# A change to a kernel

A Trainium2 kernel in Tile. Each change is traced through the code before it is run; then its result is given, and at the end why.

## The inputs

From the reference program:

~~~python
kernel_name = 'mk_conv_preact_d2_conv_nhwc32_4b165c'
def setup_inputs(seed: int = 0):
    np.random.seed(seed)
    _w = jnp.asarray
    def _rec_inputs():
        import jax
        import jax.numpy as jnp
        _gk = jax.random.key(seed)
        x = -0.0002928 + 1 * jax.random.normal(jax.random.fold_in(_gk, 1), (16, 256, 32, 32), jnp.float32)
        return x
    x = _rec_inputs()
    def _L0_conv_setup():
        import jax, jax.numpy as jnp
        import numpy as np
        B, C, W, H = (16, 256, 32, 32)
        HEADS = 4
        key = jax.random.key(seed)
        ks = jax.random.split(key, 9)
        d = C // HEADS
        return {'x': jax.random.normal(ks[0], (B, C, W, H), jnp.float32), 'Wq': jax.random.normal(ks[1], (C, C), jnp.float32) * 0.05, 'bq': jax.random.normal(ks[2], (C,), jnp.float32) * 0.05, 'Wk': jax.random.normal(ks[3], (C, C), jnp.float32) * 0.05, 'bk': jax.random.normal(ks[4], (C,), jnp.float32) * 0.05, 'Wv': jax.random.normal(ks[5], (C, C), jnp.float32) * 0.05, 'bv': jax.random.normal(ks[6], (C,), jnp.float32) * 0.05, 'rel_h': jax.random.normal(ks[7], (1, HEADS, d, 1, H), jnp.float32), 'rel_w': jax.random.normal(ks[8], (1, HEADS, d, W, 1), jnp.float32)}
    _L0_conv_all = _L0_conv_setup()
    _L0_conv_in = {k: v for k, v in _L0_conv_all.items() if k in ('Wq', 'bq', 'Wk', 'bk', 'Wv', 'bv', 'rel_h', 'rel_w', )}
    del _L0_conv_all
    def _L1_conv_setup():
        import jax, jax.numpy as jnp
        import numpy as np
        B, C, W, H = (16, 256, 32, 32)
        HEADS = 4
        key = jax.random.key(seed)
        ks = jax.random.split(key, 9)
        d = C // HEADS
        return {'x': jax.random.normal(ks[0], (B, C, W, H), jnp.float32), 'Wq': jax.random.normal(ks[1], (C, C), jnp.float32) * 0.05, 'bq': jax.random.normal(ks[2], (C,), jnp.float32) * 0.05, 'Wk': jax.random.normal(ks[3], (C, C), jnp.float32) * 0.05, 'bk': jax.random.normal(ks[4], (C,), jnp.float32) * 0.05, 'Wv': jax.random.normal(ks[5], (C, C), jnp.float32) * 0.05, 'bv': jax.random.normal(ks[6], (C,), jnp.float32) * 0.05, 'rel_h': jax.random.normal(ks[7], (1, HEADS, d, 1, H), jnp.float32), 'rel_w': jax.random.normal(ks[8], (1, HEADS, d, W, 1), jnp.float32)}
    _L1_conv_all = _L1_conv_setup()
    _L1_conv_in = {k: v for k, v in _L1_conv_all.items() if k in ('Wq', 'bq', 'Wk', 'bk', 'Wv', 'bv', 'rel_h', 'rel_w', )}
    del _L1_conv_all
    return {
        "x": x,
        "L0_conv_Wq": _L0_conv_in["Wq"],
        "L0_conv_bq": _L0_conv_in["bq"],
        "L0_conv_Wk": _L0_conv_in["Wk"],
        "L0_conv_bk": _L0_conv_in["bk"],
        "L0_conv_Wv": _L0_conv_in["Wv"],
        "L0_conv_bv": _L0_conv_in["bv"],
        "L0_conv_rel_h": _L0_conv_in["rel_h"],
        "L0_conv_rel_w": _L0_conv_in["rel_w"],
        "L1_conv_Wq": _L1_conv_in["Wq"],
        "L1_conv_bq": _L1_conv_in["bq"],
        "L1_conv_Wk": _L1_conv_in["Wk"],
        "L1_conv_bk": _L1_conv_in["bk"],
        "L1_conv_Wv": _L1_conv_in["Wv"],
        "L1_conv_bv": _L1_conv_in["bv"],
        "L1_conv_rel_h": _L1_conv_in["rel_h"],
        "L1_conv_rel_w": _L1_conv_in["rel_w"],
    }
~~~

## The kernel

This version passes the check below.

~~~python
from contextlib import ExitStack
from itertools import chain
import concourse.bass as bass
import concourse.tile as tile
from concourse import mybir
from concourse.masks import make_identity
from concourse._compat import with_exitstack
F32 = mybir.dt.float32
F32R = mybir.dt.float32r
I32 = mybir.dt.int32
AF = mybir.ActivationFunctionType
ALU = mybir.AluOpType
AX = mybir.AxisListType
SYNC = mybir.DependencyInfo(mybir.DependencyClass.Sync, mybir.DependencyReason.DATA)
P = 128
HALF = 512
G = 16
EPS = 1e-5
SHIFT = 36.0
DEN_LO = 1e-22
DEN_HI = 1e24
class Shape:
    def __init__(self, x, layers):
        self.B, self.C, self.W, self.H = x.shape
        self.N = self.W * self.H
        self.NL = len(layers)
        self.HEADS = layers[0]["rel_h"].shape[1]
        self.D = self.C // self.HEADS
        self.CC = self.C // P
        self.NT = self.N // P
        self.NH = self.N // HALF
        self.GT = self.H // G
        self.COUNT = self.C * self.W * self.GT
        assert (self.D, self.CC, self.NT, self.NH, self.NL) == (64, 2, 8, 2, 2)
def flat(ap):
    return ap.rearrange("p w h -> p (w h)")
def rows(t, h):
    return t.rearrange("p c (w h) -> p (c w) h", h=h)
@with_exitstack
def fast_path(ctx, tc, sh, x, layers, out, W, den_all, token, good, flag):
    nc = tc.nc
    B, C, H, N, CC, NT, NH, D, GT = (
        sh.B, sh.C, sh.H, sh.N, sh.CC, sh.NT, sh.NH, sh.D, sh.GT
    )
    NL = sh.NL
    Q = NT // 2
    XH = HALF // H
    xpool = ctx.enter_context(tc.tile_pool(name="xpool", bufs=5))
    gnpool = ctx.enter_context(tc.tile_pool(name="gnpool", bufs=2))
    small = ctx.enter_context(tc.tile_pool(name="small", bufs=2))
    kqpool = ctx.enter_context(tc.tile_pool(name="kqpool", bufs=2))
    vpool = ctx.enter_context(tc.tile_pool(name="vpool", bufs=2))
    ppool = ctx.enter_context(tc.tile_pool(name="ppool", bufs=12))
    apool = ctx.enter_context(tc.tile_pool(name="apool", bufs=3))
    spool = ctx.enter_context(tc.tile_pool(name="spool", bufs=2))
    fpool = ctx.enter_context(tc.tile_pool(name="fpool", bufs=2))
    opool = ctx.enter_context(tc.tile_pool(name="opool", bufs=2))
    dpool = ctx.enter_context(tc.tile_pool(name="dpool", bufs=2, space=bass.MemoryType.DRAM))
    ps_s = ctx.enter_context(tc.tile_pool(name="ps_s", bufs=1, space=bass.MemoryType.PSUM))
    xt = {}
    def load_x(b):
        xt[b] = xpool.tile([P, CC, N], F32, tag="x", name=f"x_{b}")
        for cc in range(CC):
            nc.sync.dma_start(xt[b][:, cc, :], flat(x[b, cc * P : (cc + 1) * P]))
    def load_raw(name, parts):
        raw = ppool.tile([P, 2, HALF], F32, tag="p", name=name)
        for a, (l, part) in enumerate(parts):
            nc.sync.dma_start(
                raw[:, a, :].rearrange("p (oc c) -> p oc c", c=C),
                layers[l][part].rearrange("(oc p) c -> p oc c", p=P),
            )
        return raw, parts
    raw_t = {}
    def transposed(tag, raw, parts):
        ps = psum2(tag, raw.name + "_t")
        for a in range(2):
            for cc in range(CC):
                for oc in range(CC):
                    nc.tensor.transpose(
                        ps[:, a, cc * C + oc * P : cc * C + (oc + 1) * P],
                        raw[:, a, oc * C + cc * P : oc * C + (cc + 1) * P],
                        W.ident,
                    )
        for a, which in enumerate(parts):
            raw_t[which] = ps[:, a, :]
    def taken(parts):
        for l, part in parts:
            w = {"Wq": W.wq, "Wk": W.wk, "Wv": W.wv}[part][l]
            nc.scalar.copy(w.rearrange("p a c -> p (a c)"), raw_t.pop((l, part)))
    units = [(b, 0) for b in range(3)]
    for b in range(3, B):
        units += [(b - 3, 1), (b, 0)]
    units += [(b, 1) for b in range(B - 3, B)]
    NU = len(units)
    ks, qs, abt, vts, xns = {}, {}, {}, {}, {}
    def psum2(tag, name):
        return ps_s.tile([P, 2, HALF], F32, tag=tag, name=name)
    QUARTERS = slice(0, D), slice(D, P)
    LO, HI = QUARTERS
    BANKS = ((LO, 0), (HI, 1)), ((LO, 1), (HI, 0))
    def stretches(products):
        done = []
        def word():
            if len(done) == 1:
                done.append(nc.gpsimd.memset(token, 0.0).ins)
                tc.add_manual_dep(done[1], done[0].name, SYNC, reason="first stretch done")
        def of(t):
            if t == 1:
                word()
            for ins in products(t):
                if t == 0:
                    done[:] = [ins.ins]
                elif len(done) == 2:
                    tc.add_manual_dep(ins.ins, done.pop().name, SYNC, reason="second stretch")
        of.word = word
        return of
    reds, negs, sums, rss = {}, {}, {}, {}
    def grouped(t, g):
        return t.rearrange("p c (w g t) -> p g (c w) t", g=G, t=GT)[:, g]
    def of_group(u, g, func, into, **bias):
        junk = small.tile([P, CC * sh.W, GT], F32, tag="junk", name=f"junk_{u}_{g}")
        nc.scalar.activation(
            junk, grouped(xt[units[u][0]], g), func, accum_out=into[:, g : g + 1], **bias
        )
    def norm_sums(u, gs):
        if u not in reds:
            reds[u] = small.tile([P, G], F32, tag="red", name=f"red_{u}")
        for g in gs:
            of_group(u, g, AF.Identity, reds[u])
    def zeroed(tag, name):
        pm = psum2(tag, name)[:, 0, :G]
        nc.vector.memset(pm, 0.0)
        return pm
    def mean_of_rows(pm, red):
        def products(t):
            for c in QUARTERS:
                yield nc.tensor.matmul(
                    pm[c, :], W.avg[QUARTERS[t], :D], red[QUARTERS[t], :],
                    start=False, stop=True, skip_group_check=True,
                )
        return stretches(products)
    def norm_mean(u, pm):
        def out_of_psum():
            negs[u] = small.tile([P, G], F32, tag="neg", name=f"neg_{u}")
            nc.scalar.mul(negs[u], pm, -1.0)
            sums[u] = small.tile([P, G], F32, tag="sum", name=f"sum_{u}")
        return mean_of_rows(pm, reds.pop(u)), out_of_psum
    def norm_squares(u, gs):
        for g in gs:
            of_group(u, g, AF.Square, sums[u], bias=negs[u][:, g : g + 1])
    def norm_var(u, pm):
        def out_of_psum():
            var = small.tile([P, G], F32, tag="var", name=f"var_{u}")
            nc.scalar.activation(var, pm, AF.Identity, bias=W.eps)
            rstd = small.tile([P, G], F32, tag="rstd", name=f"rstd_{u}")
            nc.gpsimd.tensor_tensor(rstd, var, W.mhalf[:, :G], ALU.pow)
            shift = small.tile([P, G], F32, tag="nshift", name=f"nshift_{u}")
            nc.gpsimd.tensor_tensor(shift, negs.pop(u), rstd, ALU.mult)
            rss[u] = (rstd, shift)
            xns[u] = gnpool.tile([P, CC, N], F32, tag="gn", name=f"xn_{u}")
        return mean_of_rows(pm, sums.pop(u)), out_of_psum
    def norm_apply(u, gs):
        rstd, shift = rss[u]
        for g in gs:
            nc.scalar.activation(
                grouped(xns[u], g),
                grouped(xt[units[u][0]], g),
                AF.Identity,
                bias=shift[:, g : g + 1],
                scale=rstd[:, g : g + 1],
            )
    def project(u, pr, which, pk):
        l = units[u][1]
        w, bias = (W.wk, W.bk) if which == "k" else (W.wq, W.bq)
        def products(t):
            for cc in range(CC):
                for rs, nh in BANKS[t]:
                    for h, c in enumerate(QUARTERS):
                        c0 = pr * P + h * D
                        yield nc.tensor.matmul(
                            pk[c, nh, :],
                            w[l][rs, cc, c0 : c0 + D],
                            xns[u][rs, cc, nh * HALF : (nh + 1) * HALF],
                            start=(t == 0 and cc == 0),
                            stop=(t == 1 and cc == CC - 1),
                            skip_group_check=True,
                        )
        def out_of_psum():
            t = kqpool.tile([P, N], F32, tag=which, name=f"{which}_{u}_{pr}")
            nc.scalar.activation(
                t.rearrange("p (a n) -> p a n", a=NH), pk, AF.Identity, bias=bias[l][:, pr : pr + 1]
            )
            (ks if which == "k" else qs)[u, pr] = t
        return stretches(products), out_of_psum
    def values(u, g, pv):
        l = units[u][1]
        if g == 0:
            vts[u] = vpool.tile([P, NT, C], F32, tag="v", name=f"v_{u}")
        pv = pv.rearrange("p a (b c) -> p a b c", c=C)
        def products(t):
            for i in range(2):
                for cc in range(CC):
                    for rs, a in BANKS[t]:
                        for x, c in enumerate(QUARTERS):
                            j0 = (4 * g + 2 * a + i) * P + x * D
                            yield nc.tensor.matmul(
                                pv[c, a, i, :],
                                xns[u][rs, cc, j0 : j0 + D],
                                W.wv[l][rs, cc, :],
                                start=(t == 0 and cc == 0 and i == 0),
                                stop=(t == 1 and cc == CC - 1 and i == 1),
                                skip_group_check=True,
                            )
        def out_of_psum():
            nc.scalar.copy(
                vts[u][:, 4 * g : 4 * g + 4, :].rearrange("p (a b) c -> p a b c", a=2), pv
            )
        return stretches(products), out_of_psum
    def positions(u, pr, pa):
        l = units[u][1]
        pa = pa.rearrange("p h (e r) -> p h e r", r=D)
        def products(t):
            if t == 1:
                return
            for j in range(NT):
                for rs, h in BANKS[0]:
                    for x, c in enumerate(QUARTERS):
                        j0 = j * P + x * D
                        yield nc.tensor.matmul(
                            pa[c, h, j, :],
                            qs[u, pr][rs, j0 : j0 + D],
                            W.rel[l][rs, pr, :],
                            start=(j == 0),
                            stop=(j == NT - 1),
                            skip_group_check=True,
                        )
        def out_of_psum():
            abt[u, pr] = kqpool.tile([P, 2, NT, D], F32, tag="abt", name=f"abt_{u}_{pr}")
            nc.scalar.copy(abt[u, pr], pa)
        return stretches(products), out_of_psum
    seeds, probs, accs, outs = {}, {}, {}, {}
    def seed(blk, j, tag):
        u, pr, half = blk
        ps = psum2(tag, f"ps_{u}_{pr}_{half}_{j}")
        ab = abt[u, pr][:, :, j, :]
        nc.vector.tensor_tensor(
            ps.rearrange("p h (w y) -> p h w y", y=H),
            ab[:, :, :H].unsqueeze(2).to_broadcast([P, 2, XH, H]),
            ab[:, :, H + half * XH : H + (half + 1) * XH]
            .unsqueeze(3)
            .to_broadcast([P, 2, XH, H]),
            ALU.add,
        )
        seeds[blk, j] = ps
    wide = {}
    def widen(u, pr):
        r = W.rel[units[u][1]][:, pr, :]
        t = gnpool.tile([P, CC, N], F32, tag="gn", name=f"wide_{u}_{pr}")[:, 0, :]
        nc.vector.tensor_tensor(
            t.rearrange("p (w y) -> p w y", y=H),
            r[:, :H].unsqueeze(1).to_broadcast([P, sh.W, H]),
            r[:, H:].unsqueeze(2).to_broadcast([P, sh.W, H]),
            ALU.add,
        )
        wide[u, pr] = t
    def scores(blk, j, tag=None):
        u, pr, half = blk
        ps = psum2(tag, f"ps_{u}_{pr}_{half}_{j}") if tag else seeds.pop((blk, j))
        columns = slice(half * HALF, (half + 1) * HALF)
        for x, c in enumerate(QUARTERS):
            for h, hs in enumerate(QUARTERS):
                j0 = j * P + x * D
                terms = [(ks[u, pr], qs[u, pr])]
                if tag:
                    terms = [(qs[u, pr], wide[u, pr])] + terms
                for i, (a, b) in enumerate(terms):
                    nc.tensor.matmul(
                        ps[c, h, :],
                        a[hs, j0 : j0 + D],
                        b[hs, columns],
                        start=bool(tag) and i == 0,
                        stop=i == len(terms) - 1,
                        skip_group_check=True,
                    )
        p = ppool.tile([P, 2, HALF], F32, tag="p", name=f"p_{u}_{pr}_{half}_{j}")
        nc.scalar.activation(p, ps, AF.Exp, bias=W.shift)
        probs[blk, j] = p
    def add_up(blk, j):
        u, pr, half = blk
        if j == 0:
            return
        if j == 1:
            accs[blk] = apool.tile([P, 2, HALF], F32, tag="acc", name=f"acc_{u}_{pr}_{half}")
            nc.vector.tensor_tensor(accs[blk], probs[blk, 0], probs[blk, 1], ALU.add)
        else:
            nc.vector.tensor_tensor(accs[blk], accs[blk], probs[blk, j], ALU.add)
    QUART = HALF // 2
    def attend(blk, po):
        u, pr, half = blk
        def products(t):
            for j in range(NT):
                p = probs[blk, j]
                for rs, a in BANKS[t]:
                    for h, c in enumerate(QUARTERS):
                        c0 = pr * P + h * D
                        yield nc.tensor.matmul(
                            po[c, a, :QUART],
                            vts[u][rs, j, c0 : c0 + D],
                            p[rs, h, a * QUART : (a + 1) * QUART],
                            start=(t == 0 and j == 0),
                            stop=(t == 1 and j == NT - 1),
                            skip_group_check=True,
                        )
        return stretches(products)
    index, rdens = {}, {}
    R = P // 4
    stacks = {}
    def fold(blk):
        acc = accs[blk]
        nc.gpsimd.dma_start(acc[:D], acc[D:], accum_op=ALU.add)
    def stack_up(blk):
        u, pr, x = blk
        if x == 0:
            stacks[u, pr] = spool.tile([P, HALF], F32, tag="stack", name=f"stack_{u}_{pr}")
        for h in range(2):
            r0 = x * D + h * R
            nc.sync.dma_start(stacks[u, pr][r0 : r0 + R, :], accs[blk][:R, h, :])
    def fold_again(blk):
        u, pr, x = blk
        acc = accs.pop(blk)
        for h in range(2):
            r0 = x * D + h * R
            nc.gpsimd.dma_start(
                stacks[u, pr][r0 : r0 + R, :], acc[R:D, h, :], accum_op=ALU.add
            )
    def sums_of_pair(u, pr, po):
        stack = stacks.pop((u, pr))
        for x, rs in enumerate(QUARTERS):
            for c, cs in enumerate(QUARTERS):
                nc.tensor.matmul(
                    po[cs, 1 - x, QUART:],
                    W.two_ones[rs, :],
                    stack[rs, c * QUART : (c + 1) * QUART],
                    start=True, stop=True, skip_group_check=True,
                )
    def take_out(blk, po, sums_too=False):
        u, pr, half = blk
        if half == 0:
            outs[u, pr] = opool.tile([P, 3, HALF], F32, tag="od", name=f"od_{u}_{pr}")
        od = outs[u, pr]
        if not sums_too:
            nc.scalar.copy(
                od[:, half, :].rearrange("p (a n) -> p a n", a=2), po[:, :, :QUART]
            )
            return
        nc.scalar.copy(
            od[:, 0:3:2, :].rearrange("p z (a n) -> p z a n", a=2),
            po.rearrange("p a (z n) -> p z a n", z=2),
        )
        n = index[blk] - 2
        for x in range(2):
            for h in range(2):
                nc.sync.dma_start(
                    den_all[h * D : (h + 1) * D, n + x, :],
                    od[h * R : P : D, 2, (1 - x) * QUART : (2 - x) * QUART],
                )
    def sums_of_p(two, po):
        for a in range(2):
            for x, blk in enumerate(two):
                for h in range(2):
                    r0 = (2 * x + h) * R
                    nc.tensor.matmul(
                        po[r0 : r0 + R, a, QUART:],
                        W.ones[:, :R],
                        accs[blk][:, h, a * QUART : (a + 1) * QUART],
                        start=True, stop=True, tile_position=(0, r0), skip_group_check=True,
                    )
    def keep_sums(od, po, n, count):
        rows_ = slice(0, 2 * count * R)
        nc.scalar.copy(
            od[rows_, 2, :].rearrange("p (a n) -> p a n", a=2), po[rows_, :, QUART:]
        )
        for x in range(count):
            for h in range(2):
                r0 = (2 * x + h) * R
                nc.sync.dma_start(
                    den_all[h * D : (h + 1) * D, n + x, :], od[r0 : r0 + 1, 2, :]
                )
    def reciprocals(u, pr, count=2):
        n = index[u, pr, 0]
        r8 = fpool.tile([P, 2, 8], F32, tag="r8", name=f"r8_{u}_{pr}")
        nc.vector.reciprocal(r8[:, :count, :], den_all[:, n : n + count, :])
        rd = dpool.tile([2, 2, HALF], F32, tag="rd", name=f"rd_{u}_{pr}")
        for x in range(count):
            nc.sync.dma_start(rd[:, x, :].rearrange("h (a b) -> h a b", b=8), r8[:, x, :])
        rdens[u, pr] = opool.tile([P, 2, HALF], F32, tag="rden", name=f"rden_{u}_{pr}")
        for h in range(2):
            nc.sync.dma_start(
                rdens[u, pr][h * D : (h + 1) * D, :count, :],
                rd[h : h + 1, :count, :].to_broadcast([D, count, HALF]),
            )
    def finish(u, pr):
        b, l = units[u]
        xs = xt[b][:, pr, :]
        o = outs.pop((u, pr))[:, 0:2, :].rearrange("p a n -> p (a n)")
        rden = rdens.pop((u, pr)).rearrange("p a n -> p (a n)")
        nc.vector.tensor_tensor(o, o, rden, ALU.mult)
        nc.vector.scalar_tensor_tensor(xs, o, W.bv[l][:, pr : pr + 1], xs, ALU.add, ALU.add)
        if l == NL - 1:
            nc.sync.dma_start(flat(out[b, pr * P : (pr + 1) * P]), xs)
    def finish_half(u, pr, half, o, rden):
        b, l = units[u]
        columns = slice(half * HALF, (half + 1) * HALF)
        xs = xt[b][:, pr, columns]
        y = outs[u, pr][:, half, :]
        nc.vector.tensor_tensor(y, o, rden, ALU.mult)
        nc.vector.scalar_tensor_tensor(xs, y, W.bv[l][:, pr : pr + 1], xs, ALU.add, ALU.add)
        nc.sync.dma_start(flat(out[b, pr * P : (pr + 1) * P])[:, columns], xs)
    def in_range(den, i):
        t = fpool.tile([P, den.shape[-1]], F32, tag=f"range{i}", name=f"range{i}", bufs=1)
        yield nc.vector.tensor_scalar(t, den, DEN_LO, None, ALU.is_ge)
        yield nc.vector.scalar_tensor_tensor(t, den, DEN_HI, t, ALU.is_le, ALU.mult)
        yield nc.vector.tensor_reduce(good[:, i : i + 1], t, AX.X, ALU.min)
    def sums_on_rows(acc, pd):
        for h, c in enumerate(QUARTERS):
            nc.tensor.matmul(
                pd[c, 0, :], W.ones[:, :D], acc[:, h, :],
                start=True, stop=True, skip_group_check=True,
            )
    def sums_on_columns(acc, pd):
        for h in range(2):
            for e in range(HALF // P):
                nc.tensor.matmul(
                    pd[:, 4 * h + e : 4 * h + e + 1],
                    acc[:, h, e * P : (e + 1) * P],
                    W.ones[:, :1],
                    start=True, stop=True, skip_group_check=True,
                )
    blocks = [(u, pr, half) for u in range(NU) for pr in range(CC) for half in range(NH)]
    for n, blk in enumerate(blocks):
        index[blk] = n
    BPU = CC * NH
    pos = {}
    ring = ["b", "c", "a", "d"]
    def nothing(*_):
        return None
    def prepare(u, b):
        x, y = ring[3], ring[2]
        if b == 0:
            return (
                values(u, 1, psum2(x, f"pv_{u}_1")),
                project(u, 1, "q", psum2(y, f"pq_{u}_1")),
            )
        if b == 1:
            return (
                project(u, 1, "k", psum2(x, f"pk_{u}_1")),
                positions(u, 1, psum2(y, f"pa_{u}_1")),
            )
        u += 1
        if u == NU:
            return (nothing, nothing), (nothing, nothing)
        if b == 2:
            return (
                project(u, 0, "q", psum2(x, f"pq_{u}_0")),
                project(u, 0, "k", psum2(y, f"pk_{u}_0")),
            )
        return (
            values(u, 0, psum2(x, f"pv_{u}_0")),
            positions(u, 0, psum2(y, f"pa_{u}_0")),
        )
    def block(n):
        blk = blocks[n]
        u, b = divmod(n, BPU)
        half = blk[2]
        before = blocks[n - 3][:2] if half == 1 and n > 2 else None
        after = blocks[n + 1] if n + 1 < len(blocks) else None
        previous = blocks[n - 1] if n > 0 else None
        one, two = u + 1 < NU, u + 2 < NU
        pieces = u + 1 < NU or b < 2
        if u + 1 == NU and b == 1:
            widen(u, 1)
        f0, f1, f2, f3 = ring
        folded = n - 1 < FOLDED
        if not pieces:
            return block_without_pieces(n, half)
        if previous:
            if half == 0:
                add_up(previous, 6)
            add_up(previous, 7)
        for j in range(1, 4):
            scores(blk, j)
        if b == 3 and u + 3 < NU and units[u + 3][0] not in xt:
            load_x(units[u + 3][0])
        (first, first_out), (second, second_out) = prepare(u, b)
        first(0)
        if b == 0 and one:
            norm_apply(u + 1, range(0, 1))
        if b == 2 and two:
            norm_sums(u + 2, range(8, 11))
        if b == 3 and two:
            norm_squares(u + 2, range(6, 9))
        seed(blk, 4, f1)
        scores(blk, 4)
        add_up(blk, 1)
        if before:
            reciprocals(*before)
        if half == 0:
            add_up(blk, 2)
        if b == 0 and one:
            norm_apply(u + 1, range(1, 5))
        if b == 1 and one:
            norm_apply(u + 1, range(15, G))
        if b == 2 and two:
            norm_sums(u + 2, range(11, G))
        if b == 3 and two:
            norm_squares(u + 2, range(9, 13))
        second(0)
        if half == 1:
            second_out()
        first.word()
        if previous and folded:
            fold(previous)
            stack_up(previous)
        first(1)
        first_out()
        seed(blk, 5, f0)
        scores(blk, 5)
        if half == 0:
            add_up(blk, 3)
            second.word()
            if previous and folded:
                fold_again(previous)
            second(1)
            second_out()
        seed(blk, 6, f1)
        scores(blk, 6)
        if half == 0:
            ring[2:] = f3, f2
        seed(blk, 7, ring[2])
        scores(blk, 7)
        if half == 1:
            add_up(blk, 2)
            add_up(blk, 3)
        add_up(blk, 4)
        if after:
            seed(after, 0, f0)
        if before:
            finish(*before)
        if n in check:
            next(checks)
        if b == 0 and one:
            norm_apply(u + 1, range(5, 10))
        if b == 3 and two:
            norm_squares(u + 2, range(13, G))
        po = psum2(ring[3], f"po_{n}")
        values_of_p = attend(blk, po)
        values_of_p(0)
        if two and b >= 2:
            mean, mean_out = (norm_mean if b == 2 else norm_var)(u + 2, zeroed(f1, f"pm_{n}"))
            mean(0)
        if after:
            scores(after, 0)
        values_of_p.word()
        if two and b >= 2:
            mean(1)
            values_of_p.word()
            mean_out()
        add_up(blk, 5)
        if after:
            for j in range(1, 4):
                seed(after, j, ring[j % 3])
        if half == 0:
            add_up(blk, 6)
        if b == 0 and one:
            norm_apply(u + 1, range(10, 15))
        if b == 1 and two:
            norm_sums(u + 2, range(0, 8))
        if b == 2 and two:
            norm_squares(u + 2, range(0, 6))
        values_of_p(1)
        if half == 1:
            if folded:
                fold_again(previous)
            take_out(blk, po)
            pos[n] = po
            return
        if n > 1:
            sums_of_pair(*blocks[n - 2][:2], po)
        take_out(blk, po, n > 1)
    flatden = den_all.rearrange("p n e -> p (n e)")
    FOLDED = len(blocks) - BPU
    checked = len(blocks) - 4 * BPU
    check = range(checked + BPU, checked + BPU + 6, 2)
    checks = in_range(flatden[:, : 8 * checked], 0)
    def block_without_pieces(n, half):
        blk = blocks[n]
        u, pr, _ = blk
        f0, f1, f2, f3 = ring
        before = blocks[n - 2][:2] if half == 0 else (u, pr)
        first = index[before + (0,)]
        if half == 0:
            add_up(blocks[n - 1], 6)
        add_up(blocks[n - 1], 7)
        for j in range(1, 4):
            scores(blk, j)
        sums_of_p(blocks[first:n], pos[n - 1])
        keep_sums(outs[before], pos[n - 1], first, n - first)
        add_up(blk, 1)
        seed(blk, 7, f2)
        add_up(blk, 2)
        add_up(blk, 3)
        for j, tag in ((4, f1), (5, f0), (6, f1)):
            scores(blk, j, tag)
        reciprocals(*before, n - first)
        scores(blk, 7)
        add_up(blk, 4)
        if half == 0:
            seed(blocks[n + 1], 0, f0)
        po = pos[n] = psum2(f3, f"po_{n}")
        values_of_p = attend(blk, po)
        values_of_p(0)
        if half == 0:
            scores(blocks[n + 1], 0)
        if half == 0:
            seed(blocks[n + 1], 1, f1)
            seed(blocks[n + 1], 2, f2)
        add_up(blk, 5)
        if half == 0:
            seed(blocks[n + 1], 3, f0)
        add_up(blk, 6)
        if half == 0:
            finish(*before)
            values_of_p(1)
            take_out(blk, po)
            return
        add_up(blk, 7)
        acc = accs.pop(blk)
        pd = psum2(f0, "pd")
        sums_on_rows(acc, pd)
        values_of_p(1)
        finish_half(u, pr, 0, outs[u, pr][:, 0, :], rdens[u, pr][:, 0, :])
        rden = rdens[u, pr][:, 1, :]
        nc.vector.reciprocal(rden, pd[:, 0, :])
        pd = psum2(f2, "pd_columns")[:, 0, : 2 * HALF // P]
        sums_on_columns(acc, pd)
        finish_half(u, pr, 1, po[:, :, :QUART], rden)
        list(in_range(flatden[:, 8 * checked : 8 * n], 1))
        list(in_range(pd, 2))
        nc.vector.tensor_reduce(good[:, 3:4], good[:, 0:3], AX.X, ALU.min)
        pc = psum2(f1, "pc")[0:1, 0, 0:1]
        nc.tensor.matmul(pc, good[:, 3:4], W.ones[:, 0:1], start=True, stop=True)
        nc.vector.tensor_copy(flag, pc)
    load_x(0)
    raw0 = load_raw("raw0", [(0, "Wq"), (0, "Wk")])
    load_x(1)
    raw1 = load_raw("raw1", [(0, "Wv"), (1, "Wv")])
    raw2 = load_raw("raw2", [(1, "Wq"), (1, "Wk")])
    W.load_rest(nc.sync, 0)
    load_x(2)
    W.load_rest(nc.sync, 1)
    def by_group(t, g0=0, g1=G):
        return t.rearrange("p c (w g t) -> p (c w) g t", g=G, t=GT)[:, :, g0:g1, :]
    def spread(t, g0=0, g1=G):
        return (
            t[:, g0:g1].unsqueeze(1).unsqueeze(3).to_broadcast([P, CC * sh.W, g1 - g0, GT])
        )
    def reduced(u, cc):
        nc.vector.tensor_reduce(
            reds[u][:, cc, :],
            xt[units[u][0]][:, cc, :].rearrange("p (w g t) -> p g w t", g=G, t=GT),
            AX.XY,
            ALU.add,
        )
    def first_mean(u, pm):
        red = reds.pop(u)
        for cc in range(CC):
            nc.tensor.matmul(pm, W.avg, red[:, cc, :], start=(cc == 0), stop=(cc == CC - 1))
        negs[u] = small.tile([P, G], F32, tag="neg", name=f"neg_{u}")
        nc.scalar.mul(negs[u], pm, -1.0)
        sums[u] = small.tile([P, G], F32, tag="sum", name=f"sum_{u}")
        xns[u] = gnpool.tile([P, CC, N], F32, tag="gn", name=f"xn_{u}")
    def centred(u, g0, g1):
        nc.vector.tensor_tensor(
            by_group(xns[u], g0, g1),
            by_group(xt[units[u][0]], g0, g1),
            spread(negs[u], g0, g1),
            ALU.add,
        )
    def rest_of_squares(u, g0):
        sq = ppool.tile([P, 2, HALF], F32, tag="p", name=f"first_sq_{u}")
        sq = sq.rearrange("p a n -> p (a n)")[:, : CC * sh.W * (G - g0) * GT].rearrange(
            "p (w g t) -> p w g t", g=G - g0, t=GT
        )
        nc.vector.tensor_tensor(sq, by_group(xns[u], g0), by_group(xns[u], g0), ALU.mult)
        nc.vector.tensor_reduce(
            sums[u][:, g0:], sq.rearrange("p w g t -> p g w t"), AX.XY, ALU.add
        )
    def first_var(u, pm):
        nc.tensor.matmul(pm, W.avg, sums.pop(u), start=True, stop=True)
        var = small.tile([P, G], F32, tag="var", name=f"var_{u}")
        nc.vector.tensor_scalar(var, pm, EPS, None, ALU.add)
        return var
    def first_rstd(u, var):
        rstd = small.tile([P, G], F32, tag="rstd", name=f"rstd_{u}")
        nc.gpsimd.tensor_tensor(rstd, var, W.mhalf[:, :G], ALU.pow)
        return rstd
    for u in range(2):
        reds[u] = small.tile([P, CC, G], F32, tag="first_red", name=f"first_red_{u}")
    G1, G2 = G // 2 + 2, G // 4
    pm0 = psum2("c", "pm_0")
    for cc in range(CC):
        reduced(0, cc)
    first_mean(0, pm0[:, 0, :G])
    transposed("a", *raw0)
    norm_squares(0, range(G1))
    centred(0, 0, G)
    rest_of_squares(0, G1)
    rstd0 = first_rstd(0, first_var(0, pm0[:, 1, :G]))
    taken(raw0[1])
    transposed("b", *raw1)
    taken(raw1[1])
    pm1 = psum2("d", "pm_1")
    for cc in range(CC):
        reduced(1, cc)
    first_mean(1, pm1[:, 0, :G])
    transposed("a", *raw2)
    for g in range(G2):
        nc.scalar.activation(
            grouped(xns[0], g), grouped(xns[0], g), AF.Identity, scale=rstd0[:, g : g + 1]
        )
    nc.vector.tensor_tensor(
        by_group(xns[0], G2), by_group(xns[0], G2), spread(rstd0, G2), ALU.mult
    )
    taken(raw2[1])
    norm_squares(1, range(0, G // 2))
    centred(1, G // 2, G)
    rest_of_squares(1, G // 2)
    (q, q_out), (k, k_out) = (
        project(0, 0, which, psum2(tag, f"p{which}_0_0")) for which, tag in (("q", "b"), ("k", "c"))
    )
    q(0)
    k(0)
    q(1)
    q_out()
    k(1)
    k_out()
    ab, ab_out = positions(0, 0, psum2("a", "pa_0_0"))
    ab(0)
    ab_out()
    var1 = first_var(1, pm1[:, 1, :G])
    for j in range(3):
        seed(blocks[0], j, ring[j])
    v, v_out = values(0, 0, psum2("d", "pv_0_0"))
    v(0)
    scores(blocks[0], 0)
    v(1)
    v_out()
    seed(blocks[0], 3, ring[0])
    rstd1 = first_rstd(1, var1)
    shift1 = small.tile([P, G], F32, tag="nshift", name="nshift_1")
    nc.vector.tensor_tensor(shift1, negs.pop(1), rstd1, ALU.mult)
    rss[1] = (rstd1, shift1)
    for n in range(len(blocks)):
        block(n)
@with_exitstack
def general_path(ctx, tc, sh, x, layers, out, W):
    nc = tc.nc
    C, H, N, CC, NT, NH, D, GT, HEADS = (
        sh.C, sh.H, sh.N, sh.CC, sh.NT, sh.NH, sh.D, sh.GT, sh.HEADS
    )
    one = ctx.enter_context(tc.tile_pool(name="g_one", bufs=1))
    gn = ctx.enter_context(tc.tile_pool(name="g_gn", bufs=2))
    work = ctx.enter_context(tc.tile_pool(name="g_work", bufs=2))
    pp = ctx.enter_context(tc.tile_pool(name="g_p", bufs=5))
    ps2 = ctx.enter_context(tc.tile_pool(name="g_ps", bufs=2, space=bass.MemoryType.PSUM))
    ps1 = ctx.enter_context(tc.tile_pool(name="g_pt", bufs=2, space=bass.MemoryType.PSUM))
    pso = ctx.enter_context(tc.tile_pool(name="g_po", bufs=2, space=bass.MemoryType.PSUM))
    rel = []
    for l, lw in enumerate(layers):
        rel_l = one.tile([P, CC, N], F32, tag=f"rel{l}", name=f"g_rel{l}")
        for hd in range(HEADS):
            r0, pr = (hd % 2) * D, hd // 2
            rh = work.tile([P, H], F32, tag="rh", name=f"g_rh{l}{hd}")
            rw = work.tile([P, sh.W], F32, tag="rw", name=f"g_rw{l}{hd}")
            nc.sync.dma_start(rh[r0 : r0 + D], lw["rel_h"][0, hd].rearrange("d x y -> d (x y)"))
            nc.sync.dma_start(rw[r0 : r0 + D], lw["rel_w"][0, hd].rearrange("d x y -> d (x y)"))
            nc.vector.tensor_tensor(
                rel_l[r0 : r0 + D, pr, :].rearrange("p (w y) -> p w y", y=H),
                rh[r0 : r0 + D].unsqueeze(1).to_broadcast([D, sh.W, H]),
                rw[r0 : r0 + D].unsqueeze(2).to_broadcast([D, sh.W, H]),
                ALU.add,
            )
        rel.append(rel_l)
    def group_mean(src, name):
        red = work.tile([P, CC, G], F32, tag="red", name=f"g_red{name}")
        for cc in range(CC):
            nc.vector.tensor_reduce(
                red[:, cc, :],
                src[:, cc, :].rearrange("p (w g t) -> p g w t", g=G, t=GT),
                AX.XY,
                ALU.add,
            )
        pm = ps1.tile([P, HALF], F32, tag="t", name=f"g_pm{name}")
        for cc in range(CC):
            nc.tensor.matmul(
                pm[:, :G], W.avg, red[:, cc, :], start=(cc == 0), stop=(cc == CC - 1)
            )
        return pm[:, :G].unsqueeze(2).to_broadcast([P, G, GT])
    def per_column(t):
        return t.unsqueeze(1).to_broadcast([P, CC * sh.W, H])
    def layer(xb, l):
        pm = group_mean(xb, f"m{l}")
        mean = work.tile([P, H], F32, tag="mean", name=f"g_mean{l}")
        nc.vector.tensor_copy(mean.rearrange("p (g t) -> p g t", t=GT), pm)
        xc = gn.tile([P, CC, N], F32, tag="gn", name=f"g_xc{l}")
        nc.gpsimd.tensor_tensor(rows(xc, H), rows(xb, H), per_column(mean), ALU.subtract)
        sq = gn.tile([P, CC, N], F32, tag="gn", name=f"g_sq{l}")
        nc.gpsimd.tensor_tensor(sq, xc, xc, ALU.mult)
        pv = group_mean(sq, f"v{l}")
        var = work.tile([P, H], F32, tag="var", name=f"g_var{l}")
        nc.vector.tensor_scalar(
            var.rearrange("p (g t) -> p g t", t=GT), pv, EPS, None, ALU.add
        )
        rstd = work.tile([P, H], F32, tag="rstd", name=f"g_rstd{l}")
        nc.gpsimd.tensor_tensor(rstd, var, W.mhalf, ALU.pow)
        nc.gpsimd.tensor_tensor(rows(xc, H), rows(xc, H), per_column(rstd), ALU.mult)
        vt = one.tile([P, NT, C], F32, tag="v", name=f"g_v{l}")
        for t in range(NT):
            pt = ps1.tile([P, HALF], F32, tag="t", name=f"g_pv{l}{t}")
            for cc in range(CC):
                nc.tensor.matmul(
                    pt[:, :C],
                    xc[:, cc, t * P : (t + 1) * P],
                    W.wv[l][:, cc, :],
                    start=(cc == 0),
                    stop=(cc == CC - 1),
                )
            nc.scalar.copy(vt[:, t, :], pt[:, :C])
        kq = {}
        for pr in range(CC):
            for which, w, bias in (("k", W.wk, W.bk), ("q", W.wq, W.bq)):
                pk = ps2.tile([P, NH, HALF], F32, tag="s", name=f"g_p{which}{l}{pr}")
                for nh in range(NH):
                    for cc in range(CC):
                        nc.tensor.matmul(
                            pk[:, nh, :],
                            w[l][:, cc, pr * P : (pr + 1) * P],
                            xc[:, cc, nh * HALF : (nh + 1) * HALF],
                            start=(cc == 0),
                            stop=(cc == CC - 1),
                        )
                t = one.tile([P, N], F32, tag=f"{which}{pr}", name=f"g_{which}{l}{pr}")
                nc.scalar.activation(
                    t.rearrange("p (a n) -> p a n", a=NH),
                    pk,
                    AF.Identity,
                    bias=bias[l][:, pr : pr + 1],
                )
                kq[which, pr] = t
        for hd in range(HEADS):
            for half in range(NH):
                block(xb, l, hd, half, kq, vt)
    def block(xb, l, hd, half, kq, vt):
        r0, pr = (hd % 2) * D, hd // 2
        rs = slice(r0, r0 + D)
        name = f"{l}_{hd}_{half}"
        ps_ = []
        for s in range(HALF // P):
            i0 = half * HALF + s * P
            ps = ps2.tile([P, NH, HALF], F32, tag="s", name=f"g_ps{name}_{s}")
            for nh in range(NH):
                jc = slice(nh * HALF, (nh + 1) * HALF)
                nc.tensor.matmul(
                    ps[:, nh, :], kq["q", pr][rs, i0 : i0 + P], kq["k", pr][rs, jc],
                    start=True, stop=False,
                )
                nc.tensor.matmul(
                    ps[:, nh, :], rel[l][rs, pr, i0 : i0 + P], kq["q", pr][rs, jc],
                    start=False, stop=True,
                )
            nmax = work.tile([P, 1], F32, tag="nmax", name=f"g_nmax{name}_{s}")
            nc.vector.tensor_reduce(nmax, ps, AX.XY, ALU.max, negate=True)
            p = pp.tile([P, N], F32, tag="p", name=f"g_p{name}_{s}")
            den = work.tile([P, 1], F32, tag="den", name=f"g_den{name}_{s}")
            nc.scalar.activation(
                p.rearrange("p (a n) -> p a n", a=NH), ps, AF.Exp, bias=nmax, accum_out=den
            )
            rden = work.tile([P, 1], F32, tag="rden", name=f"g_rden{name}_{s}")
            nc.vector.reciprocal(rden, den)
            nc.vector.tensor_scalar(p, p, rden, None, ALU.mult)
            ps_.append(p)
        po = pso.tile([P, HALF], F32, tag="o", name=f"g_po{name}")
        for j in range(NT):
            pt = ps1.tile([P, HALF], F32, tag="t", name=f"g_pt{name}_{j}")
            for s, p in enumerate(ps_):
                nc.tensor.transpose(
                    pt[:, s * P : (s + 1) * P], p[:, j * P : (j + 1) * P], W.ident
                )
            at = work.tile([P, HALF], F32, tag="at", name=f"g_at{name}_{j}")
            nc.vector.tensor_copy(at, pt)
            nc.tensor.matmul(
                po,
                vt[:, j, pr * P : (pr + 1) * P],
                at,
                start=(j == 0),
                stop=(j == NT - 1),
            )
        xs = xb[rs, pr, half * HALF : (half + 1) * HALF]
        nc.vector.scalar_tensor_tensor(
            xs, po[rs, :], W.bv[l][rs, pr : pr + 1], xs, ALU.add, ALU.add
        )
    with tc.For_i(0, sh.B, 1) as b:
        xb = one.tile([P, CC, N], F32, tag="x", name="g_x")
        for cc in range(CC):
            nc.sync.dma_start(
                xb[:, cc, :],
                x[bass.ds(b, 1), cc * P : (cc + 1) * P].rearrange("o p w h -> p (o w h)"),
            )
        for l in range(sh.NL):
            layer(xb, l)
        for cc in range(CC):
            nc.sync.dma_start(
                out[bass.ds(b, 1), cc * P : (cc + 1) * P].rearrange("o p w h -> p (o w h)"),
                xb[:, cc, :],
            )
class Weights:
    def __init__(self, tc, sh, layers, const):
        nc = tc.nc
        self.sh, self.layers = sh, layers
        def new(name, shape):
            return const.tile(shape, F32, tag=name, name=name)
        self.ident = new("ident", [P, P])
        make_identity(nc, self.ident)
        self.avg, self.ones = new("avg", [P, P]), new("ones", [P, P])
        self.two_ones = new("two_ones", [P, sh.D])
        self.mhalf, self.shift, self.eps = new("mhalf", [P, sh.H]), new("shift", [P, 1]), new("eps", [P, 1])
        for t, v in (
            (self.avg, 1.0 / sh.COUNT),
            (self.ones, 1.0),
            (self.mhalf, -0.5),
            (self.shift, -SHIFT),
            (self.eps, EPS),
        ):
            nc.vector.memset(t, v)
        nc.gpsimd.memset(self.two_ones, 0.0)
        for r0 in range(0, P, P // 4):
            c0 = r0 % sh.D
            nc.gpsimd.memset(self.two_ones[r0 : r0 + P // 4, c0 : c0 + P // 4], 1.0)
        both = range(len(layers))
        self.wq, self.wk, self.wv = (
            [new(f"{n}{l}", [P, sh.CC, sh.C]) for l in both] for n in ("Wq", "Wk", "Wv")
        )
        self.bq, self.bk, self.bv = (
            [new(f"{n}{l}", [P, sh.CC]) for l in both] for n in ("bq", "bk", "bv")
        )
        self.rel = [new(f"rel{l}", [P, sh.CC, sh.D]) for l in both]
    def load_rest(self, queue, l):
        lw, D, H = self.layers[l], self.sh.D, self.sh.H
        for hd in range(self.sh.HEADS):
            r0, pr = (hd % 2) * D, hd // 2
            for c0, part in ((0, "rel_h"), (H, "rel_w")):
                queue.dma_start(
                    self.rel[l][r0 : r0 + D, pr, c0 : c0 + H],
                    lw[part][0, hd].rearrange("d x y -> d (x y)"),
                )
            if hd == 0:
                for name in ("bq", "bk", "bv"):
                    queue.dma_start(
                        getattr(self, name)[l], lw[name].rearrange("(cc p) -> p cc", p=P)
                    )
@with_exitstack
def kernel_body(
    ctx: ExitStack,
    tc: tile.TileContext,
    x: bass.AP,
    layers: list,
    out: bass.AP,
):
    nc = tc.nc
    sh = Shape(x, layers)
    const = ctx.enter_context(tc.tile_pool(name="const", bufs=1))
    nblk = sh.NL * sh.B * sh.CC * sh.NH
    den_all = const.tile([P, nblk, 8], F32, tag="den_all", name="den_all")
    token = const.tile([1, 1], F32, tag="token", name="token")
    good = const.tile([P, 4], F32, tag="good", name="good")
    flag = const.tile([1, 1], I32, tag="flag", name="flag")
    with tc.manual_schedule():
        W = Weights(tc, sh, layers, const)
        fast_path(tc, sh, x, layers, out, W, den_all, token, good, flag)
    ok = nc.values_load(flag[0:1, 0:1], min_val=0, max_val=P)
    with tc.If(ok < P):
        general_path(tc, sh, x, layers, out, W)
_PARTS = ["Wq", "bq", "Wk", "bk", "Wv", "bv", "rel_h", "rel_w"]
def kernel(**inputs):
    import numpy as _np
    import concourse.bacc as _bacc
    import concourse.tile as _tile
    from concourse import mybir as _mybir
    from concourse.bass_utils import run_bass_kernel_spmd as _run
    nc = _bacc.Bacc("TRN2", target_bir_lowering=False, num_devices=1)
    arrays = {}
    def given(name):
        a = _np.ascontiguousarray(inputs[name])
        arrays[f"in_{name}_dram"] = a
        return nc.dram_tensor(
            f"in_{name}_dram", a.shape, _mybir.dt.from_np(a.dtype), kind="ExternalInput"
        ).ap()
    x = given("x")
    layers = [{p: given(f"L{i}_conv_{p}") for p in _PARTS} for i in range(2)]
    out = nc.dram_tensor("out_0_dram", x.shape, _mybir.dt.float32, kind="ExternalOutput").ap()
    with _tile.TileContext(nc) as tc:
        kernel_body(tc, x, layers, out)
    r = _run(nc, [arrays], core_ids=[0])
    return r.results[0]["out_0_dram"]
~~~

## The check

Each version is built for the chip and then run in the instruction-level simulator with its race detector on. The run must end, and the outputs must be finite and agree with the reference within bounds. A version can fail by a data race, a semaphore race, a deadlock, NaN or inf, wrong values, a read of memory that it has not written, or a refusal by the build. The simulator fills memory that was never written with NaN and refuses most reads of bytes that still belong to an earlier tile. Tile gives a tile its slot at its first write; tiles of one tag take their slots in the order in which the code first writes them, while other ready work may be reordered; a deadlock over slots is found when the kernel is built. The race detector takes semaphore waits and drains, with what follows from them, as order. Queue order serves between TensorE's matmuls and transposes, except in the row-tile case below; on another engine it does not order a compute instruction's write after an earlier compute instruction's read, whatever the distance. It also counts as data races, when nothing orders them, two engines on one PSUM bank and 32-partition quadrant, reads included; two matmuls from different row tiles of one tiling mode into one bank and quadrant; and two Pool instructions in which different Q7 cores both read or both write the same 16 partitions, the cores being counted from each operand's start partition. A wait on an engine's compute instruction covers its earlier compute instructions. Most reads of SBUF or PSUM bytes last written under another tensor's name are refused, padding included.

## Change 1, to the kernel above

~~~diff
--- before.py
+++ after.py
@@ -323,22 +323,22 @@
         if x == 0:
             stacks[u, pr] = spool.tile([P, HALF], F32, tag="stack", name=f"stack_{u}_{pr}")
         for h in range(2):
-            r0 = x * D + h * R
+            r0 = (1 - x) * D + h * R
             nc.sync.dma_start(stacks[u, pr][r0 : r0 + R, :], accs[blk][:R, h, :])
     def fold_again(blk):
         u, pr, x = blk
         acc = accs.pop(blk)
         for h in range(2):
-            r0 = x * D + h * R
+            r0 = (1 - x) * D + h * R
             nc.gpsimd.dma_start(
                 stacks[u, pr][r0 : r0 + R, :], acc[R:D, h, :], accum_op=ALU.add
             )
     def sums_of_pair(u, pr, po):
         stack = stacks.pop((u, pr))
-        for x, rs in enumerate(QUARTERS):
+        for rs, x in BANKS[1]:
             for c, cs in enumerate(QUARTERS):
                 nc.tensor.matmul(
-                    po[cs, 1 - x, QUART:],
+                    po[cs, x, QUART:],
                     W.two_ones[rs, :],
                     stack[rs, c * QUART : (c + 1) * QUART],
                     start=True, stop=True, skip_group_check=True,
@@ -348,22 +348,18 @@
         if half == 0:
             outs[u, pr] = opool.tile([P, 3, HALF], F32, tag="od", name=f"od_{u}_{pr}")
         od = outs[u, pr]
-        if not sums_too:
+        if sums_too:
             nc.scalar.copy(
-                od[:, half, :].rearrange("p (a n) -> p a n", a=2), po[:, :, :QUART]
-            )
-            return
-        nc.scalar.copy(
-            od[:, 0:3:2, :].rearrange("p z (a n) -> p z a n", a=2),
-            po.rearrange("p a (z n) -> p z a n", z=2),
-        )
-        n = index[blk] - 2
-        for x in range(2):
-            for h in range(2):
+                od[:, 2, :].rearrange("p (k x e) -> p k x e", x=2, e=8),
+                po[:, :, QUART:].rearrange("p x (k e) -> p k x e", e=8),
+            )
+            n = index[blk] - 2
+            for h, hs in enumerate(QUARTERS):
                 nc.sync.dma_start(
-                    den_all[h * D : (h + 1) * D, n + x, :],
-                    od[h * R : P : D, 2, (1 - x) * QUART : (2 - x) * QUART],
+                    den_all[hs, n : n + 2, :].rearrange("p x e -> p (x e)"),
+                    od[h * R : P : D, 2, :],
                 )
+        nc.scalar.copy(od[:, half, :].rearrange("p (a n) -> p a n", a=2), po[:, :, :QUART])
     def sums_of_p(two, po):
         for a in range(2):
             for x, blk in enumerate(two):
@@ -390,21 +386,24 @@
         n = index[u, pr, 0]
         r8 = fpool.tile([P, 2, 8], F32, tag="r8", name=f"r8_{u}_{pr}")
         nc.vector.reciprocal(r8[:, :count, :], den_all[:, n : n + count, :])
-        rd = dpool.tile([2, 2, HALF], F32, tag="rd", name=f"rd_{u}_{pr}")
-        for x in range(count):
-            nc.sync.dma_start(rd[:, x, :].rearrange("h (a b) -> h a b", b=8), r8[:, x, :])
-        rdens[u, pr] = opool.tile([P, 2, HALF], F32, tag="rden", name=f"rden_{u}_{pr}")
-        for h in range(2):
+        rd = dpool.tile([P, count * 8], F32, tag=f"rd{count}", name=f"rd_{u}_{pr}")
+        nc.sync.dma_start(rd, r8[:, :count, :].rearrange("p x e -> p (x e)"))
+        rden = opool.tile([P, 2 * HALF], F32, tag="rden", name=f"rden_{u}_{pr}")
+        rdens[u, pr] = rden
+        rd = rd.rearrange("(h k) e -> h (k e)", h=2)
+        for h, hs in enumerate(QUARTERS):
             nc.sync.dma_start(
-                rdens[u, pr][h * D : (h + 1) * D, :count, :],
-                rd[h : h + 1, :count, :].to_broadcast([D, count, HALF]),
+                rden[hs, : count * HALF],
+                rd[h : h + 1].to_broadcast([D, count * HALF]),
             )
     def finish(u, pr):
         b, l = units[u]
         xs = xt[b][:, pr, :]
-        o = outs.pop((u, pr))[:, 0:2, :].rearrange("p a n -> p (a n)")
-        rden = rdens.pop((u, pr)).rearrange("p a n -> p (a n)")
+        od = outs.pop((u, pr))
+        o = od[:, 0:2, :].rearrange("p x (k e) -> p x k e", e=8)
+        rden = rdens.pop((u, pr)).rearrange("p (k x e) -> p x k e", x=2, e=8)
         nc.vector.tensor_tensor(o, o, rden, ALU.mult)
+        o = od[:, 0:2, :].rearrange("p a n -> p (a n)")
         nc.vector.scalar_tensor_tensor(xs, o, W.bv[l][:, pr : pr + 1], xs, ALU.add, ALU.add)
         if l == NL - 1:
             nc.sync.dma_start(flat(out[b, pr * P : (pr + 1) * P]), xs)
@@ -513,7 +512,7 @@
         if b == 2 and two:
             norm_sums(u + 2, range(11, G))
         if b == 3 and two:
-            norm_squares(u + 2, range(9, 13))
+            norm_squares(u + 2, range(9, 12))
         second(0)
         if half == 1:
             second_out()
@@ -544,43 +543,49 @@
         add_up(blk, 4)
         if after:
             seed(after, 0, f0)
-        if before:
-            finish(*before)
         if n in check:
             next(checks)
         if b == 0 and one:
             norm_apply(u + 1, range(5, 10))
         if b == 3 and two:
-            norm_squares(u + 2, range(13, G))
+            norm_squares(u + 2, range(12, 14))
         po = psum2(ring[3], f"po_{n}")
         values_of_p = attend(blk, po)
         values_of_p(0)
-        if two and b >= 2:
-            mean, mean_out = (norm_mean if b == 2 else norm_var)(u + 2, zeroed(f1, f"pm_{n}"))
+        if two and b == 2:
+            mean, mean_out = norm_mean(u + 2, zeroed(f1, f"pm_{n}"))
             mean(0)
         if after:
             scores(after, 0)
         values_of_p.word()
-        if two and b >= 2:
+        if two and b == 2:
             mean(1)
-            values_of_p.word()
             mean_out()
+        if previous and folded and half == 1:
+            fold_again(previous)
         add_up(blk, 5)
+        if before:
+            finish(*before)
+        if half == 0:
+            add_up(blk, 6)
         if after:
             for j in range(1, 4):
                 seed(after, j, ring[j % 3])
-        if half == 0:
-            add_up(blk, 6)
         if b == 0 and one:
             norm_apply(u + 1, range(10, 15))
         if b == 1 and two:
             norm_sums(u + 2, range(0, 8))
         if b == 2 and two:
             norm_squares(u + 2, range(0, 6))
+        if b == 3 and two:
+            norm_squares(u + 2, range(14, G))
+            var, var_out = norm_var(u + 2, po[:, 0, QUART : QUART + G])
+            var(0)
         values_of_p(1)
         if half == 1:
-            if folded:
-                fold_again(previous)
+            if b == 3 and two:
+                var(1)
+                var_out()
             take_out(blk, po)
             pos[n] = po
             return
@@ -638,8 +643,8 @@
         pd = psum2(f0, "pd")
         sums_on_rows(acc, pd)
         values_of_p(1)
-        finish_half(u, pr, 0, outs[u, pr][:, 0, :], rdens[u, pr][:, 0, :])
-        rden = rdens[u, pr][:, 1, :]
+        finish_half(u, pr, 0, outs[u, pr][:, 0, :], rdens[u, pr][:, :HALF])
+        rden = rdens[u, pr][:, HALF:]
         nc.vector.reciprocal(rden, pd[:, 0, :])
         pd = psum2(f2, "pd_columns")[:, 0, : 2 * HALF // P]
         sums_on_columns(acc, pd)
~~~

### Trace

1. The hunks, in order.
- `stack_up`, `fold_again`: the stack rows of half x move from `x * D` to `(1 - x) * D`.
- `sums_of_pair`: loops over `BANKS[1]`, writes bank x of `po`, columns `QUART:`.
- `take_out`: the sums get their own ScalarE copy into `od[:, 2, :]`, laid out (k x e); two DMAs into `den_all` replace four; the value copy comes last.
- `reciprocals`: DRAM tile `rd` becomes [128, count*8], tag `rd{count}`; `rden` becomes [128, 1024].
- `finish`: `o` and `rden` get 4-D views.
- `block`: `norm_squares` ranges become 6-9, 9-12, 12-14, 14-16; `finish` moves after `add_up(blk, 5)`; `fold_again` for half 1 moves before it; `add_up(blk, 6)` moves before the seeds; one `values_of_p.word()` goes; `norm_var` writes `po[:, 0, QUART : QUART + G]` instead of a `zeroed` tile, with `var(0)` before `values_of_p(1)` and `var(1)` after it.
- Last block: `rdens` slices follow the new shape.

2. Stack and banks. `BANKS[1]` is ((LO, 1), (HI, 0)). Half 0 now lies in rows 64-127 (h=0: 64-95, h=1: 96-127) and half 1 in rows 0-63. So LO rows (half 1) go to bank 1 and HI rows (half 0) go to bank 0: bank x holds half x. The pairing of row tile and bank is that of the last `attend` stretch, `BANKS[1]`, which precedes these matmuls on TensorE, so no bank changes row tile there. Closed.

3. Layout of the sums. Output partition c*64 + h*32 + r, bank x, column QUART + m holds the sum for head h, half x, query c*256 + m. The copy places m = k*8 + e at `od` offset k*16 + x*8 + e, k in 0..31: 512 elements. The DMA reads partitions h*32 and h*32 + 64, 1024 elements, into 64 partitions of 16. Partition h*64 + c*32 + k receives (x, e), which is query (c*32 + k)*8 + e of block n + x. That matches `den_all[p, n+x, e]` as `keep_sums` also writes it.

4. `reciprocals` and `finish`. With count 2, a row of `rd` is (x e), and row h of the rearranged view is (k x e) with k in 0..63, 1024 elements. `finish` views it as p x k e, against `o` with query k*8 + e. They agree. With count 1 the row is (k e), 512 elements, read as `[:, :HALF]`; `[:, HALF:]` is written by `nc.vector.reciprocal` before `finish_half` reads it. Both operands have three free dims in SBUF, starting at partition 0.

5. Moved `finish` and `fold_again`. `finish(*before)` in block n (half 1) pops the `od` tile of blocks n-3, n-2. The next "od" tile is first written in `take_out` of block n+1, so two slots still serve. `norm_sums` on a batch whose layer 0 ended at unit u-3 runs at b=1 of unit u; its last `finish` ran in b=1 of unit u-2. `fold_again(previous)` pops `accs` after `add_up(previous, 7)` and `fold`, before `sums_of_pair` of block n+1. It comes after `values_of_p.word()` on Pool. All closed.

6. Group coverage. `norm_squares` covers 0-6 at b=2, then 6-9, 9-12, 12-14, 14-16 at b=3, and `sums.pop(u)` in `norm_var` follows the last range.

7. Values of the variance without `zeroed`. `mean_of_rows` uses `start=False` throughout. `values_of_p(0)` at j=0 issues `start=True` for (LO rows, bank 0) into c = LO and c = HI. The Trainium skill, "PSUM — Partial Sum Buffer", states that such a matmul clears the written-bits of the whole bank on the quadrants it writes, and that a later matmul without the flag overwrites where the bit is clear. Columns 256-271 of bank 0 are clear, so `var(0)` overwrites and `var(1)` adds. No NaN is carried in, and the attend sums in columns 0-255 keep their bits. `sums_of_p` with `start=True` on `pos[n - 1]` concerns only the last unit, where `two` is false.

8. Row tiles on bank 0 of `po`, at b=3 with `two`, first at n=3. TensorE order there:
- `values_of_p(0)`: rows LO into bank 0, rows HI into bank 1.
- `scores(after, 0)`: tag f0, other banks.
- `var(0)`: rows LO (`W.avg[QUARTERS[0], :D]`) into bank 0, partitions 0-63 and 64-127.
- `values_of_p(1)`: `BANKS[1]`, first (LO, 1), then (HI, 0): rows HI into bank 0.
- `var(1)`: rows HI into bank 0.

All have 64 rows and 64 columns, so one tiling mode. `var(0)` and the HI matmuls of `values_of_p(1)` are different row tiles on the same bank and quadrants. The same page states that different row tiles may not use one bank at the same time, whatever the columns, and that software must order them. Is there a wait between them?

9. The waits. `values_of_p.word()` runs once, after `scores(after, 0)`. It makes the Pool memset wait on the last matmul of `values_of_p(0)`. `done` then has two entries, so the `word()` inside `values_of_p(1)` adds nothing, and its first matmul waits on that memset alone. That covers TensorE up to the end of `values_of_p(0)`, not `var(0)`, which is issued later. The operands of `values_of_p(1)`, `probs[blk, j]` and `vts[u]`, were all written before `values_of_p(0)` read them; no new wait arises. The seeds and `norm_squares(14, 16)` precede `var(0)` or do not depend on it. The word of `var` itself is created only in `var(1)`, after `values_of_p(1)` in the code, and only the first matmul of `var(1)` waits on it.

10. Could the shared `token` add order? The memset of `var` follows the memset of `values_of_p` on Pool, so it gives nothing to `values_of_p(1)`. Does a tracked dependency appear? `var(0)` writes 256-271 and `attend` writes 0-255; both are TensorE writes, which have queue order only. Between the last matmul of `var(0)` and the first HI write to bank 0 stand just two LO matmuls into bank 1. Nothing in the printed lines orders the pair. In the earlier version this matmul had its own tile under tag f1, so the pair did not exist.

11. Remaining places. `var(1)` waits on `var(0)` through its word and shares row tile HI with the last attend writes to bank 0. `var_out` reads bank 0 on ScalarE after `var(1)`, then `take_out` reads on the same engine. At b=2 the second `values_of_p.word()` was already a no-op. `mean_out` still reads f1 before the seed into `ring[1]`. The "gn" tile of unit u+2 is first written in the next block, as before. DRAM tags grow by little and "rden" keeps its size.

12. Weighing. Layouts, values and slots close. The one fault found is the unordered pair `var(0)` (rows 0-63) and `values_of_p(1)` (rows 64-127) on bank 0 of `po`, present on every schedule from block 3. The doubt is an incidental semaphore wait added by the builder, which the code does not show. The forecast is a data race on that PSUM bank.

Verdict before the run: it fails with a data race (chance of passing: 22 in 100).

### Result

The version failed with a data race.

~~~text
PsumBankConflict: PSUM bank conflict (core 0): PE WRITE(po_3_1226) and the earlier PE WRITE(po_3_1226) both use PSUM bank 6, partitions 0-31, and nothing orders them: the earlier instruction is PE instruction #683 and engine PE is only synchronized with PE instructions through #682. PSUM collision: two Tensor Engine matmuls from different row tiles (stationary operands at SBUF partitions 0 and 64, tiling mode 64x64) write the same PSUM bank quadrant (partitions 0-63 and 0-63) without ordering. The PE array runs different row tiles of one tiling mode concurrently; on trn2 this is NRT error 1004 (PSUM_COLLISION) at 4 or more fp32 columns per matmul and silently wrong sums at 1-2 columns.
Prior Instruction I-1281 :  PE Matmult wait:S[Activation_49]>=128 out=[dt.float32@po_3_1226_set+256:[[1024, 64], [1, 16]]] in=[dt.float32@sum_2_1008_set:[[16, 64], [1, 16]], dt.float32@avg_69_set:[[128, 64], [1, 64]]] start_tensor_calc=False stop_tensor_calc=True tile_size=(64, 64) tile_position=(0, 0) 
Current Instruction I-1285 :  PE Matmult out=[dt.float32@po_3_1226_set:[[1024, 64], [1, 256]]] in=[dt.float32@p_0_1_1_0_1000_set+65536:[[1024, 64], [1, 256]], dt.float32@v_0_366_set+131200:[[2048, 64], [1, 64]]] start_tensor_calc=False stop_tensor_calc=False tile_size=(64, 64) tile_position=(64, 0) 
~~~

## Trying a fix

Steps 8 to 10 found this pair. I-1281, PE #683, is the first matmul of `var(0)`, stationary at partition 0; I-1285 is the first HI matmul of `values_of_p(1)` into bank 6, stationary at partition 64. The wait must reach past #683 to the end of `var(0)`.

~~~diff
--- before.py
+++ after.py
@@ -558,5 +558,6 @@
         if after:
             scores(after, 0)
-        values_of_p.word()
+        if not two or b != 3:
+            values_of_p.word()
         if two and b == 2:
             mean(1)
@@ -582,4 +583,5 @@
             var, var_out = norm_var(u + 2, po[:, 0, QUART : QUART + G])
             var(0)
+            var.word()
         values_of_p(1)
         if half == 1:
~~~

At b=3 `var.word()` puts a Pool memset behind all of `var(0)`; the memset made inside `values_of_p(1)` follows it on Pool, and the first matmul waits for that one. Both LO stretches are thus complete before any second stretch. The memsets now follow `fold_again`, whose DMAs need nothing issued later, so no cycle appears. The remaining risk is a fault in the layouts or moved lines that block 3 hid, which is small. Chance of passing: 85 in 100.

The patched version passed the check.

The pass confirms the wait through `var(0)` and the variance kept in bank 0 of `po`; the patched version was not run on a chip. The patch cures the fault. "Both LO stretches" is wrong: `values_of_p(0)` also has HI rows, into bank 1. Given up: at b=3 the memset awaited by `values_of_p(1)` no longer precedes `fold_again`. The separate f1 tile should also serve at its earlier place, before the seeds and with all of `norm_squares` ahead of it, but that takes back this part of the change.

## Why change 1 failed

The rule is in the Trainium skill's "PSUM — Partial Sum Buffer": matmuls from different row tiles of one tiling mode must not write one bank and quadrant unordered, even on disjoint columns. Before the change the variance had a `zeroed` tile under tag f1, and bank 0 of `po` changed row tile only across `values_of_p.word()`.

A chip could meet the fault too: the page reports error 1004 for such writes at 4 or more fp32 columns per matmul when they overlap in time.

The trace in hindsight. Steps 8 to 10 decided it. Step 5 covered only the steady gap of five units; for batches 0 and 15 the last `finish` of layer 0 and `norm_sums(u + 2, range(0, 8))` share one block (block 5 for batch 0), where `finish` comes first in the code. The first result settles the doubt of step 12: no incidental wait orders the pair. The patched version keeps the layouts of steps 2 to 4 and the variance without `zeroed` of step 7, and its pass bears both out.

To carry over. When a small matmul moves into spare columns of a PSUM bank that a row-tiled accumulation is using, list the row tile of each write to that bank and quadrant in issue order, and check that every change of row tile within one tiling mode has a wait or an explicit drain that covers the latest write of the other row tile, not only an earlier one.
